# A change to a kernel

A Trainium2 kernel in raw Bass. Each change is traced through the code before it is run; then its result is given, and at the end why.

## The kernel

This version passes the check below. Parts that the changes do not touch are left out, as marked.

~~~python
from contextlib import ExitStack
import concourse.bass as bass
from concourse import mybir
ALU = mybir.AluOpType
ACT = mybir.ActivationFunctionType
AX = mybir.AxisListType
F32 = mybir.dt.float32
I32 = mybir.dt.int32
P = 128
# ... lines 10 to 16 stand in the diff
    GROUPS, _, FK, IMG2 = x_patches.shape
    SEQ = 2
    IMG = IMG2 // SEQ
    TXT = txt_t.shape[-1]
    T = 1 + IMG + TXT
    TOK = SEQ * T
    DM = out.shape[2]
    DC = DM // P
    DI = d_skip.shape[0] * d_skip.shape[1]
    CH = DI // P
    NQ = 4
    DQ = P // NQ
    J = P // DQ
    NI = a_log.shape[3]
    NS = NQ * NI
    UNITS = CH * NI
# ... lines 33 to 35 left out
    R = w_dt.shape[0]
    H = sw3.shape[0]
    BATCH = GROUPS * SEQ
    ROWS = BATCH * T
    XRING, SLOTS, HRING = 8, 2, 5
    LEAD = 4
# ... lines 42 to 52 stand in the diff
    out_rows = out.rearrange("b t d -> (b t) d")
    with ExitStack() as whole:
        def sem(name):
            return whole.enter_context(nc.semaphore(name))
        def sb_in(stack, name, shape, dt=F32):
            return stack.enter_context(nc.sbuf_tensor(name, shape, dt))
        psum = whole.enter_context(nc.psum_tensor("psum", [P, 8, 512], F32))
# ... lines 60 to 70 left out
        with ExitStack() as ctx:
            def sb(name, shape, dt=F32):
                return sb_in(ctx, name, shape, dt)
# ... lines 74 to 77 left out
            win = sb("win", [P, DC, 2 * DI])
# ... lines 79 to 96 left out
            ident = sb("ident", [P, P])
# ... lines 98 to 108 left out
            soft = sb("soft", [P, CH, TOK])
            xs = sb("xs", [P, 2, CH, TOK])
            sz = sb("sz", [P, 2, CH, TOK])
# ... lines 112 to 118 stand in the diff
            xr = sb("xr", [P, XRING, J, TOK])
            y = sb("y", [P, 2, CH, TOK])
            h2 = sb("h2", [P, 2, SEQ, DM])
            plus = sb("plus", [P, T])
            st2 = sb("st2", [P, SEQ, 6])
# ... lines 124 to 128 left out
            gate = sb("gate", [P, TOK])
# ... lines 130 to 136 stand in the diff
            gb = sb("gb", [P, 1 + E])
# ... lines 138 to 150 left out
            best = sb("best", [P, MT])
# ... lines 152 to 162 stand in the diff
            eb3_rows = sb("eb3_rows", [E, 2, DM])
            eb3r, eb3x = eb3_rows[:, 0], eb3_rows[:, 1]
            in_delta = delta4[:].rearrange("p h j c t -> p (h j c t)")
# ... lines 166 to 169 left out
            at = in_u[:, 0:2 * E * H].rearrange("p (m e h) -> p m e h", m=2, e=E)
            xm = in_u[:, 2 * E * H:2 * E * H + MT * DM].rearrange("p (m d) -> p m d", m=MT)
            in_ring = xr[:].rearrange("p k j t -> p (k j t)")
            a1 = in_ring[:, 0:MT * E * H].rearrange("p (m e h) -> p m e h", m=MT, e=E)
            zt = in_ring[:, MT * E * H:(MT + 2) * E * H].rearrange("p (m e t) -> p m e t", m=2, e=E)
# ... lines 175 to 180 stand in the diff
            YB, AB, BB, CB = 4, 5, 6, 7
            def slot(k):
                lo = (k % SLOTS) * 1024
# ... lines 184 to 189 stand in the diff
                    return soft[:].rearrange("p c t -> p (c t)")[:, 0:SEQ * DM].rearrange("p (s d) -> p s d", s=SEQ)
# ... lines 191 to 229 left out
            const_pool = sem("const_pool")
# ... lines 231 to 267 left out
            scattered = sem("scattered")
# ... lines 269 to 275 stand in the diff
            GATE_STEPS = 17
# ... lines 277 to 291 left out
            z_mm = sem("z_mm")
# ... lines 293 to 296 left out
            b_in = sem("b_in")
# ... lines 298 to 304 left out
            delta_done = sem("delta_done")
# ... lines 306 to 311 stand in the diff
            c_dve = sem("c_dve")
            c_pool = sem("c_pool")
            red_mm = sem("red_mm")
            y_done = sem("y_done")
            h2_mm = sem("h2_mm")
            h2_ev = sem("h2_ev")
# ... lines 318 to 342 left out
            const_loads = [
# ... lines 344 to 347 left out
                (b3[:], sb3.partition_broadcast(P)), (lng[:], s_ln_g), (lnb[:], s_ln_b),
            ]
# ... lines 350 to 356 stand in the diff
            def need(e, semaphore, value):
                if not isinstance(value, int) or value > 0:
                    e.wait_ge(semaphore, value)
            def runs(g):
                return not isinstance(g, int) or 0 <= g < GROUPS
            def over_steps(e, body, first=None, ready=None, later=None, last=None):
                for i in range(-2, GROUPS + 1):
# ... lines 364 to 370 left out
                        later()
# ... lines 372 to 381 stand in the diff
                    def load_patches(g):
# ... lines 383 to 390 left out
                    def keep_delta(g, half):
                        need(sp, delta_in[half], 16 * NQ * (g - 1))
                        rows = delta_scratch[g % 2, half].rearrange("j d (z t) -> (j d) z t", t=T)
# ... lines 394 to 396 left out
                    def spread(rows, dst, half, done):
                        for q in range(NQ):
# ... lines 399 to 405 stand in the diff
                        spread(u_scratch[g % 2, half], u4, half, u_in)
# ... lines 407 to 413 left out
                    def rows_out(buf, p, lo, done):
                        for q in range(NQ):
# ... lines 416 to 426 stand in the diff
                            sp.wait_ge(u_done, 1 + half)
                            keep_u(0, half)
                            spread_delta(0, half)
# ... lines 430 to 435 stand in the diff
# ... lines 436 to 441 left out
                    def body(i):
# ... lines 443 to 450 left out
# ... lines 451 to 459 stand in the diff
                        if runs(i + 1):
# ... lines 461 to 463 left out
                            for half in range(2):
                                sp.wait_ge(u_done, 2 * i + 3 + half)
# ... lines 466 to 488 left out
                    sp.wait_ge(const_pool, CONST_POOL)
                    for a in range(2):
# ... lines 491 to 496 stand in the diff
                        for dst, src in EW:
                            sp.dma_start(dst, src).then_inc(ew_in, 16)
                    def expert_biases():
# ... lines 500 to 505 stand in the diff
# ... lines 506 to 511 left out
                def _(pe):
# ... lines 513 to 530 left out
                    def center(g):
                        pe.wait_ge(img_done, g + 1)
                        pe.wait_ge(txt_in, 16 * SEQ * (g + 1))
                        for c in range(DC):
                            for k in range(DC):
                                mm = pe.matmul(pair(CB)[:, c], (cent_d if c == k else neg_mean)[:], h0[:, g % HRING, k],
                                               start=(k == 0), stop=(k == DC - 1))
                        mm.then_inc(cent_mm, 1)
                    def var(g):
                        pe.wait_ge(sq_done, g + 1)
                        for k in range(DC):
                            mm = pe.matmul(var_ps, mean_w[:], sq[:, k], start=(k == 0), stop=(k == DC - 1))
                        mm.then_inc(var_mm, 1)
                    def proj_x(g, p, half):
                        if half == 0:
                            pe.wait_ge(xh_done, g + 1)
                        elif runs(g - 4):
                            pe.wait_ge(x2t_ev, g - 3)
                        else:
                            need(pe, delta_done, 2 * g)
                        project(p, x_bank(half), 2 * half * P).then_inc(xi_mm, 1)
                    def convolve(g, half):
                        pe.wait_ge(xi_ev, 2 * g + 1 + half)
                        for c in range(2):
                            at = 2 * half + c
                            for t in range(TAPS):
                                mm = pe.matmul(conv_bank(half)[:, c].rearrange("p (s t) -> p s t", s=SEQ), conv_d[:, at, t],
                                               xi[:, at, :, t:t + T], start=(t == 0), stop=(t == TAPS - 1))
                        mm.then_inc(conv_mm, 1)
# ... lines 560 to 571 left out
                    def proj_bcdt(g, p):
                        if isinstance(g, int) and g == 0:
                            pe.wait_ge(const_in, CONST_IN)
                        pe.wait_ge(xs_done, 2 * g + 2)
                        for c in range(CH):
                            mm = pe.matmul(dbl_ps, wx[:, c], xs[:, p, c], start=(c == 0), stop=(c == CH - 1))
                        mm.then_inc(dbl_mm, 1)
# ... lines 579 to 589 left out
                    def reduce_states(i, k):
# ... lines 591 to 597 left out
                        for j in range(J):
# ... lines 599 to 604 stand in the diff
# ... lines 605 to 617 left out
                    def h2_turn(g):
# ... lines 619 to 623 left out
                        for k in range(DC):
                            for s in range(SEQ):
                                mm = pe.transpose(x2t_ps[:, k, s], h2n[0:T, s, k * P:(k + 1) * P], ident[0:T, 0:T])
                        mm.then_inc(x2t_mm, 1)
                    def ffn_in(g):
                        pe.wait_ge(x2t_ev, g + 1)
                        if g < GROUPS - 2:
# ... lines 631 to 637 stand in the diff
                                               start=(k == 0), stop=(k == DC - 1))
                        mm.then_inc(f12_mm, 1)
                    def v_center(g):
                        pe.wait_ge(v_done, g + 1)
                        if runs(g + 3):
                            pe.wait_ge(sz_done, 2 * g + 7)
                        elif g == GROUPS - 3:
                            pe.wait_ge(h2_ev, GROUPS)
                        pe.matmul(vc_ps(g), cent_h[:], vv_of(g), start=True, stop=True).then_inc(vc_mm, 1)
                    def v_var(g):
                        pe.wait_ge(vsq_done, g + 1)
                        pe.matmul(vvar_ps(g), mean_w[:], vsq[:], start=True, stop=True).then_inc(vvar_mm, 1)
# ... lines 650 to 659 left out
                    def bias_rows():
                        pe.wait_ge(ew_in, EW_IN)
                        pe.wait_ge(pool_c, 4)
                        pe.wait_ge(sz_done, 2 * GROUPS)
                        for x in range(E):
                            mm = pe.matmul(psum[0:E, CB, 0:DM], selb_e[:, x], e3[:, x], start=(x == 0), stop=(x == E - 1))
                        mm.then_inc(eb3_mm, 1)
                    def before_first():
# ... lines 668 to 672 left out
                        var(1)
                        for half in range(2):
# ... lines 675 to 680 stand in the diff
                        out_proj(GROUPS - 1)
                        h2_turn(GROUPS - 2)
                        v_center(GROUPS - 3)
# ... lines 684 to 686 left out
                    def body(i):
                        p = i % 2
                        if i == -1:
                            return before_first()
                        if i == GROUPS:
                            return after_last()
# ... lines 693 to 700 stand in the diff
                                tokens(i + 2, 1)
                            if k == 1 and runs(i + 1):
                                proj_bcdt(i + 1, 1 - p)
                            if k == 2 and runs(i + 2):
                                center(i + 2)
                            if k == 3 and runs(i - 3):
                                ffn_out(i - 3)
                            if k == 3 and runs(i + 1):
                                proj_delta(i + 1)
                            if k == 7 and runs(i - 1):
                                out_proj(i - 1)
                            if k == 6 and runs(i - 2):
                                h2_turn(i - 2)
                            if k == 9 and runs(i - 2):
                                ffn_in(i - 2)
                            if k == 9 and runs(i + 2):
                                convolve(i + 2, 0)
                            if k == 13 and runs(i + 1):
                                proj_z(i + 1, 1 - p, 0)
                            if k == 13 and runs(i + 1):
                                proj_z(i + 1, 1 - p, 1)
                            if k == 12 and runs(i + 2):
                                convolve(i + 2, 1)
                            if k == 7 and runs(i + 2):
                                proj_x(i + 2, p, 0)
                            if k == 5 and runs(i + 2):
                                var(i + 2)
                            if k == 7 and runs(i + 2):
                                proj_x(i + 2, p, 1)
                            if k == 1 and runs(i - 3):
                                v_var(i - 3)
                    def idle_turns(n):
                        for _ in range(n):
                            pe.matmul(psum[:, YB, 0:P], mean_w[:], mean_w[:], start=True, stop=True)
                    def first():
                        pe.wait_ge(const_pool, CONST_POOL)
# ... lines 737 to 761 left out
                    def turn_rows(m):
# ... lines 763 to 767 left out
                        mm.then_inc(xmt_mm, 1)
                    def gates(m):
# ... lines 770 to 772 left out
                        for k in range(DC):
                            mm = pe.matmul(psum[:, CB, m * (1 + E):(m + 1) * (1 + E)], xmt[:, k, m], gw[:, k],
# ... lines 775 to 785 stand in the diff
                            for k in range(DC):
                                mm = pe.matmul(psum[:, 2 * j + half, :], xmt[:, k, m],
                                               (e1, e2)[j][:, k, half * 512:(half + 1) * 512],
                                               start=(k == 0), stop=(k == DC - 1))
                        mm.then_inc(h12_mm, 1)
# ... lines 791 to 844 left out
                def _(act):
                    def exps(i, p, k):
                        c, n, v = k // NI, k % NI, UNITS * i + k
                        if k == 0:
# ... lines 849 to 864 stand in the diff
                        nc.scalar.activation(xh[:, p], pair(CB), ACT.Copy).then_inc(cent_done, 1)
                    def square(g):
                        nc.scalar.activation(sq[:], pair(CB), ACT.Square).then_inc(sq_done, 1)
                    def rstd_out(g):
# ... lines 869 to 871 left out
                        nc.scalar.activation(rstd_ps, lnv[:], ACT.Exp, scale=-0.5).then_inc(rstd_done, 1)
# ... lines 873 to 877 left out
                    def x_silu(g, p, half):
# ... lines 879 to 883 left out
                        ins.then_inc(xs_done, 1)
                    def z_silu(g, p, half):
                        act.wait_ge(z_mm, 2 * g + 1 + half)
                        need(act, y_done, CH // 2 * (g - 2) + half + 1)
                        nc.scalar.activation(sz[:, p, 2 * half:2 * half + 2], z_bank(half), ACT.Silu).then_inc(sz_done, 1)
# ... lines 889 to 894 stand in the diff
                        need(act, delta_done, 2 * g)
                        nc.scalar.activation(in_banks(soft), dt_banks, ACT.Abs).then_inc(abs_done, 2)
                    def softplus_exp(g):
                        act.wait_ge(abs_done, 2 * g + 2)
                        nc.scalar.activation(soft[:], soft[:], ACT.Exp, scale=-1.0).then_inc(spe_done, 1)
# ... lines 900 to 975 left out
                    def body(i):
# ... lines 977 to 981 left out
                        for k in range(UNITS):
                            if runs(i):
# ... lines 984 to 989 stand in the diff
# ... lines 990 to 1106 left out
                def _(dve):
# ... lines 1108 to 1121 stand in the diff
                                                cbc[:, p, k % NI].unsqueeze(1).to_broadcast([P, J, TOK]),
                                                ALU.mult).then_inc(c_dve, 1)
                    def y_out(g, p, half):
                        dve.wait_ge(red_mm, UNITS * g + 2 * NI * (half + 1))
                        need(dve, h2_mm, g - 1)
                        nc.vector.tensor_tensor(y[:, p, 2 * half:2 * half + 2], pair(YB), sz[:, p, 2 * half:2 * half + 2],
                                                ALU.mult).then_inc(y_done, 1)
# ... lines 1129 to 1149 left out
                    def delta_out(g):
                        dve.wait_ge(spl_done, g + 1)
                        need(dve, u_done, 2 * g)
                        for half in range(2):
                            dve.wait_ge(delta_out_s[half], 16 * (g + 2))
                        nc.vector.scalar_tensor_tensor(out=in_banks(delta), in0=dt_banks, scalar=0.0, in1=in_banks(soft),
                                                       op0=ALU.max, op1=ALU.add).then_inc(delta_done, 2)
                    def ln2_stats(g):
# ... lines 1158 to 1160 left out
                        ins.then_inc(st2_done, 1)
                    def ln2_ready(g):
                        dve.wait_ge(st2_done, g + 1)
                        need(dve, lv2_done, g)
                    def ln2_moments(g):
                        for s in range(SEQ):
# ... lines 1167 to 1175 stand in the diff
                        else:
                            ffn_free(dve, g)
                        nc.vector.scalar_tensor_tensor(out=vv_of(g), in0=f12_ps(g)[:, 1], scalar=b2[:, 0:1], in1=gate_of(g),
                                                       op0=ALU.add, op1=ALU.mult).then_inc(v_done, 1)
# ... lines 1180 to 1198 left out
                    def body(i):
# ... lines 1200 to 1202 left out
                            return before_first()
                        if i == GROUPS:
                            return after_last()
                        for k in range(UNITS):
                            if k == 1 and runs(i - 2):
# ... lines 1208 to 1233 stand in the diff
                        ins.then_inc(idx_step, 1)
                        dve.wait_ge(idx_step, count[0])
                    def rows():
# ... lines 1237 to 1399 left out
                def _(pool):
# ... lines 1401 to 1418 stand in the diff
                                                cbc[:, p, k % NI].unsqueeze(1).to_broadcast([P, J, TOK]),
                                                ALU.mult).then_inc(c_pool, 1)
                    def u_out(g, p):
                        pool.wait_ge(delta_done, 2 * g + 2)
                        if g == 0:
                            pool.wait_ge(u_done, 1)
                            nc.gpsimd.tensor_tensor(u[:, 2:], delta[:, 2:], xs[:, p, 2:], ALU.mult).then_inc(u_done, 1)
# ... lines 1426 to 1431 stand in the diff
                        nc.gpsimd.iota(prio_i[:], [[-1, E]], base=E, channel_multiplier=0).then_inc(pool_c, 1)
# ... lines 1433 to 1435 left out
                        nc.gpsimd.tensor_copy(selb_e[:].rearrange("p a b -> p (a b)")[:, 0:E * E:E + 1],
                                              selb[:].to_broadcast([P, E])).then_inc(pool_c, 1)
                        nc.gpsimd.tensor_copy(prio[:], prio_i[:]).then_inc(pool_c, 1)
                    def body(i):
                        p = i % 2
                        q = 1 - p
# ... lines 1442 to 1448 stand in the diff
# ... lines 1449 to 1453 left out
                    nc.gpsimd.memset(ident[:], 0.0).then_inc(const_pool, 1)
                    nc.gpsimd.memset(mean_w[:], 1.0 / DM).then_inc(const_pool, 1)
                    nc.gpsimd.memset(plus[:], 1.0).then_inc(const_pool, 1)
# ... lines 1457 to 1466 stand in the diff
                    pool.wait_ge(idx_step, IDX_STEPS)
                    pool.wait_ge(h2_out, 16 * GROUPS)
                    for m in range(MT):
                        nc.gpsimd.indirect_dma_start(out=hg[:, m], out_offset=None, in_=h2_scratch,
# ... lines 1471 to 1477 stand in the diff
# ... lines 1478 to 1506 left out
def kernel(**inputs):
# ... lines 1508 to 1514 left out
    B, C, HW, _ = a["x"].shape
    PATCH, SEQ = 16, 2
    S = HW // PATCH
    G = B // SEQ
    DM = a["tok_W"].shape[0]
    R = a["attn_W_dt"].shape[0]
    E, H, _ = a["ffn_ew1"].shape
# ... lines 1522 to 1526 left out
    NS = a["attn_A_log"].shape[1]
# ... lines 1528 to 1547 left out
    T = 1 + S * S + a["txt"].shape[1]
# ... lines 1549 to 1552 left out
~~~

## The check

Each version is built for the chip and then run in the instruction-level simulator with its race detector on. The run must end, and the outputs must be finite and agree with the reference within bounds. A version can fail by a data race, a semaphore race, a deadlock, NaN or inf, wrong values, a read of memory that it has not written, or a refusal by the build. The simulator fills memory that was never written with NaN and refuses most reads of bytes that still belong to an earlier tile.

## Change 1, to the kernel above

~~~diff
--- before.py
+++ after.py
@@ -10,7 +10,8 @@
 EPS = 1e-5
 BIG = 1e30
 A_TOP = -1e-26
-ON_POOL = (1, 3, 8, 10, 12, 14)
+TURNED = 0
+ON_POOL = ((2, 3, 4, 6, 8, 10, 11, 12, 14),)
 def fusion_kernel(nc, x_patches, txt_t, tok_w, tok_b, cls_t, pos_t, w_in, conv_w, conv_b, w_x, w_dt, b_dt,
                   a_log, d_skip, w_out, index_b, index_t, sw1, sb1, sw2, sb2, sw3, sb3, s_ln_g, s_ln_b,
                   gate_w, sg_b, eg_b, exp_bias, ew1, eb1, ew2, eb2, ew3, eb3, sel_ln_g, sel_ln_b, out):
@@ -42,11 +43,23 @@
     M = index_b.shape[0] * index_b.shape[1]
     MT = M // P
     E = gate_w.shape[2] - 1
-    ON_DVE = tuple(k for k in range(UNITS) if k not in ON_POOL)
-    N_DVE, N_POOL = len(ON_DVE), len(ON_POOL)
+    def on_pool(g):
+        return ON_POOL[g % len(ON_POOL)]
+    def pool_products(g, k):
+        return sum(len(on_pool(a)) for a in range(g)) + sum(x < k for x in on_pool(g))
+    def dve_products(g, k):
+        return UNITS * g + k - pool_products(g, k)
+    ALL_DVE = dve_products(GROUPS, 0)
+    MADE = NI - 1
+    def turned(k):
+        return k % NI == TURNED
+    def made(g, k):
+        return MADE * CH * g + MADE * (k // NI) + (k % NI) - (k % NI > TURNED)
+    ALL_MADE = made(GROUPS, 0)
     bc_scratch = nc.dram_tensor("bc_scratch", (2, 2 * NS, TOK), F32, kind="Internal").ap()
     u_scratch = nc.dram_tensor("u_scratch", (2, 2, J, DQ, 2 * TOK), F32, kind="Internal").ap()
     delta_scratch = nc.dram_tensor("delta_scratch", (2, 2, J, DQ, 2 * TOK), F32, kind="Internal").ap()
+    diag_scratch = nc.dram_tensor("diag_scratch", (2, T * (SEQ * NQ * T + 1)), F32, kind="Internal").ap()
     h2_scratch = nc.dram_tensor("h2_scratch", (ROWS, DM), F32, kind="Internal").ap()
     h2_groups = h2_scratch.rearrange("(g s t) d -> g t s d", s=SEQ, t=T)
     out_groups = out.rearrange("(g s) t d -> g t s d", s=SEQ)
@@ -112,7 +125,9 @@
             dbl = sb("dbl", [64, TOK])
             delta = sb("delta", [P, CH, TOK])
             u = sb("u", [P, CH, TOK])
-            bbc = sb("bbc", [P, 2, NI, TOK])
+            bbc = sb("bbc", [P, 2, MADE, TOK])
+            diag = sb("diag", [P, 2, SEQ, NQ, T])
+            ut = sb("ut", [P, CH, SEQ, P])
             cbc = sb("cbc", [P, 2, NI, TOK])
             delta4 = sb("delta4", [P, 2, J, 2, TOK])
             u4 = sb("u4", [P, 2, J, 2, TOK])
@@ -130,7 +145,6 @@
             vv = sb("vv", [P, TOK])
             vsq = sb("vsq", [P, TOK])
             ob = sb("ob", [P, SEQ, DM])
-            e1 = sb("e1", [P, DC, E * H])
             e2 = sb("e2", [P, DC, E * H])
             e3 = sb("e3", [P, E, DM])
             gw = sb("gw", [P, DC, 1 + E])
@@ -152,11 +166,11 @@
             hot = sb("hot", [P, MT, E])
             two = sb("two", [P, MT, 2])
             wts = sb("wts", [P, MT, 2])
-            est = sb("est", [P, MT, E, 6])
             emv = sb("emv", [P, MT, E, 2])
             eve = sb("eve", [P, MT, E])
             ers = sb("ers", [P, MT, E])
             ebs = sb("ebs", [P, MT, E])
+            e1 = win
             in_conv = conv_d[:].rearrange("p a b c -> p (a b c)")
             eb1b = in_conv[:, 0:E * H]
             eb2b = in_conv[:, E * H:2 * E * H]
@@ -175,6 +189,7 @@
             res = in_ring[:, (MT + 2) * E * H:(MT + 2) * E * H + MT * DM].rearrange("p (m d) -> p m d", m=MT)
             og = bbc[:].rearrange("p a n t -> p (a n t)")[:, 0:MT * DM].rearrange("p (m d) -> p m d", m=MT)
             xmt = cbc[:].rearrange("p a n t -> p (a n t)")[:, 0:DC * MT * P].rearrange("p (k m t) -> p k m t", k=DC, m=MT)
+            est = ut[:].rearrange("p c s t -> p (c s t)")[:, 0:MT * E * 6].rearrange("p (m e x) -> p m e x", m=MT, e=E)
             lnb_row = xr[:, 0, 3, 0:P]
             gw3 = xr[:, 1].rearrange("p j t -> p (j t)")[:, 0:DM]
             flat = psum[:].rearrange("p b t -> p (b t)")
@@ -184,6 +199,7 @@
                 return flat[:, lo:lo + UNIT]
             def pair(bank):
                 return psum[:, bank, 0:2 * TOK].rearrange("p (c t) -> p c t", c=2)
+            ut_ps = flat[0:T, 0:CH * SEQ * P].rearrange("p (c s d) -> p c s d", c=CH, s=SEQ)
             h2_ps = psum[0:T, AB, 0:SEQ * DM].rearrange("p (s d) -> p s d", s=SEQ)
             def h2_of(g):
                 if g == GROUPS - 1:
@@ -269,7 +285,7 @@
             GW = [(gw[:], gate_w), (gb[:, 0:1], sg_b.partition_broadcast(P)), (gb[:, 1:], eg_b.partition_broadcast(P)),
                   (xb[:], exp_bias.partition_broadcast(P)), (selg[:], sel_ln_g), (selb[:], sel_ln_b)]
             GW_IN = 16 * len(GW)
-            EW = [(e1[:], ew1), (e2[:], ew2), (e3[:], ew3)]
+            EW = [(e2[:], ew2), (e3[:], ew3)]
             EW_IN = 16 * len(EW)
             EB = [(eb1b, eb1.partition_broadcast(P)), (eb2b, eb2.partition_broadcast(P)), (eb3r, eb3)]
             EB_IN = 16 * len(EB)
@@ -306,6 +322,12 @@
             u_out_s = (sem("u_out_lo"), sem("u_out_hi"))
             delta_out_s = (sem("delta_out_lo"), sem("delta_out_hi"))
             u_done = sem("u_done")
+            ut_mm = sem("ut_mm")
+            ut_ev = sem("ut_ev")
+            diag_out = sem("diag_out")
+            diag_in = sem("diag_in")
+            bu_mm = sem("bu_mm")
+            e1_in = sem("e1_in")
             exp_done = sem("exp_done")
             dbu_done = sem("dbu_done")
             scan_done = sem("scan_done")
@@ -350,7 +372,8 @@
             TOKEN_IN = 16 * len(token_loads)
             CONV_IN = 16 * len(conv_loads)
             CONST_IN = 16 * len(const_loads)
-            CONST_POOL = 8
+            B_IN = 16 * NQ * (1 if TURNED in (0, NI - 1) else 2)
+            CONST_POOL = 9
             DVE_TOKENS = 3 + 2 * DC
             DVE_CONV = DVE_TOKENS + CH * TAPS
             CONST_DVE = DVE_CONV + 8 + CH
@@ -372,10 +395,17 @@
                     if i == GROUPS - 1 and last is not None:
                         last()
             def product_done(e, i, k):
-                if k in ON_POOL:
-                    e.wait_ge(c_pool, N_POOL * i + ON_POOL.index(k) + 1)
+                if k in on_pool(i):
+                    e.wait_ge(c_pool, pool_products(i, k) + 1)
                 else:
-                    e.wait_ge(c_dve, N_DVE * i + ON_DVE.index(k) + 1)
+                    e.wait_ge(c_dve, dve_products(i, k) + 1)
+            def slot_free(e, i, k):
+                back = (k - SLOTS) % UNITS
+                step = i if k >= SLOTS else i - 1
+                if step < 0 or back in on_pool(step):
+                    need(e, scan_done, UNITS * i + k - SLOTS + 1)
+                else:
+                    e.wait_ge(c_dve, dve_products(step, back) + 1)
             with nc.Block() as block:
                 @block.sync
                 def _(sp):
@@ -399,7 +429,7 @@
                             sp.dma_start(dst[q * DQ:(q + 1) * DQ, half].rearrange("p j c t -> p j (c t)"),
                                          rows.rearrange("j d x -> d j x")).then_inc(done[half], 16)
                     def half_free(g, half):
-                        need(sp, dbu_done, UNITS * (g - 1) + UNITS // 2 * (half + 1))
+                        need(sp, dbu_done, made(g - 1, UNITS // 2 * (half + 1)))
                         need(sp, exp_done, UNITS * (g - 1) + UNITS // 2 * (half + 1))
                     def spread_u(g, half):
                         sp.wait_ge(u_out_s[half], 16 * (g + 1))
@@ -416,11 +446,34 @@
                             rows = bc_scratch[p, lo + q * NI:lo + (q + 1) * NI].rearrange("n t -> (n t)")
                             sp.dma_start(buf[q * DQ:(q + 1) * DQ, p].rearrange("p n t -> p (n t)"),
                                          rows.partition_broadcast(DQ)).then_inc(done, 16)
+                    def b_rows_out(p):
+                        for q in range(NQ):
+                            for lo, hi, at in ((0, TURNED, 0), (TURNED + 1, NI, TURNED)):
+                                if lo < hi:
+                                    rows = bc_scratch[p, q * NI + lo:q * NI + hi].rearrange("n t -> (n t)")
+                                    sp.dma_start(bbc[q * DQ:(q + 1) * DQ, p, at:at + hi - lo].rearrange("p n t -> p (n t)"),
+                                                 rows.partition_broadcast(DQ)).then_inc(b_in, 16)
+                    def diag_flat(g):
+                        return diag_scratch[g % 2, 0:SEQ * NQ * T * T].rearrange("(t x) -> t x", t=T)
+                    def diag_keep(g):
+                        need(sp, diag_in, 16 * (g - 1))
+                        if g == 0:
+                            sp.wait_ge(diag_out, 32)
+                        lines = diag_scratch[g % 2].rearrange("(t x) -> t x", t=T)[:, 0:SEQ * NQ * T]
+                        spots = lines.rearrange("t (s q z) -> q s t z", s=SEQ, q=NQ)[:, :, :, 0]
+                        for s in range(SEQ):
+                            sp.dma_start(spots[:, s], dbl[TURNED:NS:NI, s * T:(s + 1) * T],
+                                         allow_slow_non_contiguous=True).then_inc(diag_out, 16)
+                    def diag_load(g):
+                        sp.wait_ge(diag_out, 16 * SEQ * (g + 2))
+                        need(sp, bu_mm, CH * (g - 1))
+                        sp.dma_start(diag[0:T, g % 2].rearrange("p s q t -> p (s q t)"), diag_flat(g)).then_inc(diag_in, 16)
                     def before_first():
                         sp.wait_ge(dbl_ev, 1)
                         sp.dma_start(bc_scratch[0], dbl[0:2 * NS, :]).then_inc(bc_out, 16)
+                        diag_keep(0)
                         sp.wait_ge(bc_out, 16)
-                        rows_out(bbc, 0, 0, b_in)
+                        b_rows_out(0)
                         for half in range(2):
                             sp.wait_ge(delta_done, 1 + half)
                             keep_delta(0, half)
@@ -430,6 +483,7 @@
                             spread_u(0, half)
                             if half == 0:
                                 rows_out(cbc, 0, NS, c_in)
+                                diag_load(0)
                         sp.wait_ge(tok_mm, 2)
                         load_patches(2)
                         sp.wait_ge(cent_mm, 2)
@@ -451,9 +505,11 @@
                         if runs(i + 1):
                             sp.wait_ge(dbl_ev, i + 2)
                             sp.dma_start(bc_scratch[p], dbl[0:2 * NS, :]).then_inc(bc_out, 16)
+                            diag_keep(i + 1)
                             sp.wait_ge(bc_out, 16 * (i + 2))
-                            rows_out(bbc, p, 0, b_in)
+                            b_rows_out(p)
                             rows_out(cbc, p, NS, c_in)
+                            diag_load(i + 1)
                         if runs(i - 3):
                             sp.wait_ge(o_done, i - 2)
                             sp.dma_start(out_groups[i - 3], ob[0:T]).then_inc(out_out, 16)
@@ -491,6 +547,7 @@
                         for half in range(2):
                             sp.dma_start(delta_scratch[a, half].rearrange("j d x -> (j d) x"),
                                          delta[:, 2 * half:2 * half + 2].rearrange("p c t -> p (c t)")).then_inc(delta_out_s[half], 16)
+                        sp.dma_start(diag_flat(a), diag[0:T, 0].rearrange("p s q t -> p (s q t)")).then_inc(diag_out, 16)
                     def experts():
                         for dst, src in GW:
                             sp.dma_start(dst, src).then_inc(gw_in, 16)
@@ -500,6 +557,8 @@
                         sp.wait_ge(conv_mm, 2 * GROUPS)
                         for dst, src in EB:
                             sp.dma_start(dst, src).then_inc(eb_in, 16)
+                        sp.wait_ge(z_mm, 2 * GROUPS)
+                        sp.dma_start(e1[:], ew1).then_inc(e1_in, 16)
                     over_steps(sp, body, None, None, experts, expert_biases)
                     sp.wait_ge(out_out, 16 * (GROUPS - 2))
                     for g in (GROUPS - 2, GROUPS - 1):
@@ -599,6 +658,29 @@
                             mm = pe.matmul(y_ps[j * DQ:(j + 1) * DQ], fold[:], xr[:, k % XRING, j],
                                            start=False, stop=(n == NI - 1))
                         mm.then_inc(red_mm, 1)
+                    def turn_u(g):
+                        pe.wait_ge(u_done, 2 * g + 2)
+                        slot_free(pe, g, TURNED)
+                        for c in range(CH):
+                            for s in range(SEQ):
+                                mm = pe.transpose(ut_ps[:, c, s], u[:, c, s * T:(s + 1) * T], ident[:])
+                        mm.then_inc(ut_mm, 1)
+                    def times_b(i, k):
+                        c = k // NI
+                        pe.wait_ge(ut_ev, i + 1)
+                        pe.wait_ge(diag_in, 16 * (i + 1))
+                        slot_free(pe, i, k)
+                        lo = (k % SLOTS) * 1024
+                        for j in range(J):
+                            for s in range(SEQ):
+                                a = lo + j * TOK + s * T
+                                cut = min(T, 512 - a % 512)
+                                for x, z in ((0, cut), (cut, T)):
+                                    for q in range(NQ):
+                                        if x < z:
+                                            mm = pe.matmul(flat[q * DQ:(q + 1) * DQ, a + x:a + z], ut[0:T, c, s, j * DQ:(j + 1) * DQ],
+                                                           diag[0:T, i % 2, s, q, x:z], start=True, stop=True)
+                        mm.then_inc(bu_mm, 1)
                     def out_proj(g):
                         pe.wait_ge(y_done, CH // 2 * (g + 1))
                         if runs(g + 2):
@@ -631,7 +713,7 @@
                             pe.wait_ge(h2_ev, g + 2)
                         else:
                             pe.wait_ge(scan_done, UNITS * GROUPS)
-                            pe.wait_ge(c_dve, N_DVE * GROUPS)
+                            pe.wait_ge(c_dve, ALL_DVE)
                         for a in range(2):
                             for k in range(DC):
                                 mm = pe.matmul(f12_ps(g)[:, a], w12[:, k, a * H:(a + 1) * H], x2t[:, k].rearrange("p s t -> p (s t)"),
@@ -675,6 +757,8 @@
                             proj_x(1, 1, half)
                         for half in range(2):
                             convolve(1, half)
+                        turn_u(0)
+                        times_b(0, TURNED)
                         for half in range(2):
                             proj_z(0, 0, half)
                     def after_last():
@@ -693,8 +777,18 @@
                         for k in range(UNITS):
                             if i == GROUPS - 1 and k == 13:
                                 bias_rows()
+                            if k == 1 and runs(i):
+                                times_b(i, 4)
+                            if k == 5 and runs(i):
+                                times_b(i, 8)
+                            if k == 9 and runs(i):
+                                times_b(i, 12)
+                            if k == 14 and runs(i + 1):
+                                times_b(i + 1, 0)
                             if runs(i):
                                 reduce_states(i, k)
+                            if k == 13 and runs(i + 1):
+                                turn_u(i + 1)
                             if k == 0 and runs(i - 3):
                                 v_center(i - 3)
                             if k == 0 and runs(i + 2):
@@ -775,11 +869,13 @@
                                            start=(k == 0), stop=(k == DC - 1))
                         mm.then_inc(gate_mm, 1)
                     def hidden(m, j):
+                        if m == 0 and j == 0:
+                            pe.wait_ge(e1_in, 16)
                         if m >= 1:
                             pe.wait_ge(a_done, 2 * m - 1 + j)
                         elif j == 0:
                             pe.wait_ge(scan_done, UNITS * GROUPS)
-                            pe.wait_ge(c_dve, N_DVE * GROUPS)
+                            pe.wait_ge(c_dve, ALL_DVE)
                         else:
                             pe.wait_ge(o_done, GROUPS)
                         for half in range(2):
@@ -849,16 +945,20 @@
                             act.wait_ge(delta_in[0], 16 * NQ * (i + 1))
                         if k == UNITS // 2:
                             act.wait_ge(delta_in[1], 16 * NQ * (i + 1))
-                        back = (k - SLOTS) % UNITS
-                        step = i if k >= SLOTS else i - 1
-                        if back in ON_POOL:
-                            need(act, scan_done, v - SLOTS + 1)
+                        if turned(k):
+                            need(act, red_mm, v - XRING + 1)
+                            to = xr[:, k % XRING].rearrange("p j t -> p (j t)")
                         else:
-                            need(act, c_dve, N_DVE * step + ON_DVE.index(back) + 1)
+                            slot_free(act, i, k)
+                            to = slot(k)
                         for j in range(J):
-                            ins = nc.scalar.activation(slot(k)[:, j * TOK:(j + 1) * TOK], delta4[:, c // 2, j, c % 2], ACT.Exp,
+                            ins = nc.scalar.activation(to[:, j * TOK:(j + 1) * TOK], delta4[:, c // 2, j, c % 2], ACT.Exp,
                                                        scale=a_neg[:, c, j, n:n + 1])
                         ins.then_inc(exp_done, 1)
+                    def ut_copy(g):
+                        act.wait_ge(ut_mm, g + 1)
+                        need(act, bu_mm, CH * g)
+                        nc.scalar.activation(ut[0:T], ut_ps, ACT.Copy).then_inc(ut_ev, 1)
                     def center_out(g, p):
                         act.wait_ge(cent_mm, g + 1)
                         need(act, z_mm, 2 * g - 2)
@@ -889,6 +989,7 @@
                     def dbl_copy(g):
                         act.wait_ge(dbl_mm, g + 1)
                         need(act, bc_out, 16 * g)
+                        need(act, diag_out, 16 * SEQ * (g + 1) if g else 0)
                         nc.scalar.activation(dbl[0:2 * NS + R, :], dbl_ps, ACT.Copy).then_inc(dbl_ev, 1)
                     def softplus_abs(g):
                         act.wait_ge(dt_mm, 2 * g + 2)
@@ -984,6 +1085,8 @@
                                 exps(i, p, k)
                             if k == WINDOW:
                                 window(i, p)
+                            if k == 0 and runs(i):
+                                ut_copy(i)
                             if k == 2 and runs(i - 3):
                                 v_square(i - 3)
                             if k == 5 and runs(i - 3):
@@ -1108,14 +1211,19 @@
                     def scan(i, k):
                         v = UNITS * i + k
                         dve.wait_ge(exp_done, v + 1)
-                        dve.wait_ge(dbu_done, v + 1)
                         x = xr[:, k % XRING].rearrange("p j t -> p (j t)")
-                        nc.vector.tensor_tensor_scan(x if k in ON_POOL else slot(k), slot(k), x, 0.0,
+                        decay, added = slot(k), x
+                        if turned(k):
+                            dve.wait_ge(bu_mm, CH * i + k // NI + 1)
+                            decay, added = x, slot(k)
+                        else:
+                            dve.wait_ge(dbu_done, made(i, k) + 1)
+                        nc.vector.tensor_tensor_scan(x if k in on_pool(i) else slot(k), decay, added, 0.0,
                                                      ALU.mult, ALU.add).then_inc(scan_done, 1)
                     def times_c(i, p, k):
-                        if k in ON_POOL:
+                        if k in on_pool(i):
                             return
-                        if k == ON_DVE[0]:
+                        if dve_products(i, k) == dve_products(i, 0):
                             dve.wait_ge(c_in, 16 * NQ * (i + 1))
                         dve.wait_ge(scan_done, UNITS * i + k + 1)
                         nc.vector.tensor_tensor(xr[:, k % XRING], slot(k).rearrange("p (j t) -> p j t", j=J),
@@ -1167,9 +1275,13 @@
                             ins = nc.vector.bn_aggr(mv2[0:T, s], st2[0:T, s])
                         ins.then_inc(mv2_done, 1)
                     def ffn_gate(g):
+                        ffn_first(g)
+                        ffn_second(g)
+                    def ffn_first(g):
                         dve.wait_ge(fs_done, g + 1)
                         nc.vector.scalar_tensor_tensor(out=gate_of(g), in0=f12_ps(g)[:, 0], scalar=b1[:, 0:1], in1=gate_of(g),
                                                        op0=ALU.add, op1=ALU.mult).then_inc(gate_done, 1)
+                    def ffn_second(g):
                         dve.wait_ge(gate_done, g + 1)
                         if g < GROUPS - 2:
                             need(dve, f3_mm, g)
@@ -1208,26 +1320,28 @@
                                 ln2_ready(i - 2)
                             if runs(i):
                                 scan(i, k)
+                            if k == 0 and runs(i - 2):
+                                ln2_moments(i - 2)
+                            if k == 1 and runs(i - 1):
+                                y_out(i - 1, q, 1)
                             if k == 3 and runs(i + 2):
                                 image_tokens(i + 2)
-                            if k == 1 and runs(i - 1):
-                                y_out(i - 1, q, 1)
+                            if k == 7 and runs(i + 1):
+                                delta_out(i + 1)
                             if k == 9 and runs(i + 2):
                                 normalize(i + 2, p)
-                            if k == 7 and runs(i + 1):
-                                delta_out(i + 1)
+                            if k == 11 and runs(i):
+                                y_out(i, p, 0)
+                            if k == 15 and runs(i - 2):
+                                ffn_first(i - 2)
                             if runs(i):
                                 times_c(i, p, k)
-                            if k == 0 and runs(i - 2):
-                                ln2_moments(i - 2)
-                            if k == 15 and runs(i - 2):
-                                ffn_gate(i - 2)
                             if k == 4 and runs(i - 3):
                                 v_norm(i - 3)
+                            if k == 15 and runs(i - 2):
+                                ffn_second(i - 2)
                             if k == 15 and runs(i - 1):
                                 ln2_stats(i - 1)
-                            if k == 10 and runs(i):
-                                y_out(i, p, 0)
                     count = [0]
                     def index(ins):
                         count[0] += 1
@@ -1401,18 +1515,20 @@
                     def dbu(i, p, k):
                         c, n, v = k // NI, k % NI, UNITS * i + k
                         if k == 0:
-                            pool.wait_ge(b_in, 16 * NQ * (i + 1))
+                            pool.wait_ge(b_in, B_IN * (i + 1))
                             pool.wait_ge(u_in[0], 16 * NQ * (i + 1))
                         if k == UNITS // 2:
                             pool.wait_ge(u_in[1], 16 * NQ * (i + 1))
                         if isinstance(i, int) and i == 0 and k == 0:
                             pool.wait_ge(const_pe, 1)
+                        if turned(k):
+                            return
                         need(pool, red_mm, v - XRING + 1)
                         nc.gpsimd.tensor_tensor(xr[:, k % XRING], u4[:, c // 2, :, c % 2],
-                                                bbc[:, p, n].unsqueeze(1).to_broadcast([P, J, TOK]),
+                                                bbc[:, p, n - (n > TURNED)].unsqueeze(1).to_broadcast([P, J, TOK]),
                                                 ALU.mult).then_inc(dbu_done, 1)
                     def times_c(i, p, k):
-                        if k == ON_POOL[0]:
+                        if k == on_pool(i)[0]:
                             pool.wait_ge(c_in, 16 * NQ * (i + 1))
                         pool.wait_ge(scan_done, UNITS * i + k + 1)
                         nc.gpsimd.tensor_tensor(xr[:, k % XRING], xr[:, k % XRING],
@@ -1426,6 +1542,7 @@
                             return
                         for half in range(2):
                             need(pool, u_out_s[half], 16 * g)
+                        pool.wait_ge(ut_mm, g)
                         nc.gpsimd.tensor_tensor(u[:], delta[:], xs[:, p], ALU.mult).then_inc(u_done, 2)
                     def expert_constants():
                         nc.gpsimd.memset(half_neg[:], -0.5).then_inc(pool_c, 1)
@@ -1442,7 +1559,7 @@
                         if i == 6:
                             expert_constants()
                         for k in range(UNITS):
-                            if runs(i) and k in ON_POOL:
+                            if runs(i) and k in on_pool(i):
                                 times_c(i, p, k)
                             if k + LEAD < UNITS:
                                 if runs(i):
@@ -1457,10 +1574,11 @@
                     nc.gpsimd.memset(delta[:], BIG).then_inc(const_pool, 1)
                     nc.gpsimd.memset(xi[:], 0.0).then_inc(const_pool, 1)
                     nc.gpsimd.memset(eps[:], EPS).then_inc(const_pool, 1)
-                    pool.wait_ge(const_pool, 6)
+                    nc.gpsimd.memset(diag[:, 0], 0.0).then_inc(const_pool, 1)
+                    pool.wait_ge(const_pool, 7)
                     nc.gpsimd.affine_select(out=ident[:], in_=ident[:], compare_op=ALU.not_equal, fill=1.0, base=0,
                                             pattern=[[-1, P]], channel_multiplier=1).then_inc(const_pool, 1)
-                    pool.wait_ge(const_pool, 7)
+                    pool.wait_ge(const_pool, 8)
                     nc.gpsimd.tensor_copy(plus[0:T], ident[0:T, 0:T]).then_inc(const_pool, 1)
                     over_steps(pool, body)
                     pool.wait_ge(exp_done, UNITS * GROUPS)
@@ -1471,7 +1589,7 @@
                                                      in_offset=bass.IndirectOffsetOnAxis(ap=row_i[:, m:m + 1], axis=0)
                                                      ).then_inc(hg_in[m], 16)
                     def shared_rows():
-                        pool.wait_ge(dbu_done, UNITS * GROUPS)
+                        pool.wait_ge(dbu_done, ALL_MADE)
                         pool.wait_ge(out_out, 16 * GROUPS)
                         for m in range(MT):
                             nc.gpsimd.indirect_dma_start(out=og[:, m], out_offset=None, in_=out_rows,
~~~

### Trace

1. Hunks in order.
 - `ON_POOL` becomes nested, and `on_pool`, `pool_products`, `dve_products`, `made`, `turned` and `diag_scratch` are new.
 - `bbc` shrinks to 3 rows; `diag` and `ut` are new. `e1` aliases `win`, `est` aliases `ut`, and `ut_ps` lies on banks 0-1.
 - New semaphores are `ut_mm`, `ut_ev`, `diag_out`, `diag_in`, `bu_mm` and `e1_in`. `CONST_POOL` goes to 9, and `B_IN` and `slot_free` appear.
 - SP gets `b_rows_out`, `diag_keep`, `diag_load`, zeroing DMAs and a late `e1` load.
 - PE gets `turn_u`, `times_b` and an `e1_in` wait.
 - ACT exponentials of turned units go to `xr`; `ut_copy` and a `dbl_copy` wait are added.
 - DVE `scan` swaps operands for turned units. `y_out` moves to k=11, other calls are reordered, and `ffn_gate` is split.
 - Pool skips turned `dbu`, `u_out` waits on `ut_mm`, and one memset is added.

2. Sizes. NI=4, CH=4 and UNITS=16 fit the literals `times_b(i, 4)`, 8 and 12. Turned units are 0, 4, 8 and 12, all in slot 0. `ut_ps` has 4·2·128 = 1024 floats, exactly slot 0. SBUF loses `e1` and two TOK rows of `bbc` and gains 4 KiB of `ut` plus 4·TOK floats of `diag`. `hidden` reads two halves of 512, so `e1` is 1024 wide per DC and drops 8 KiB at DC=2. The total shrinks.

3. Does the diagonal land correctly? With X = SEQ·NQ·T, a spot is at t·(X+1) + s·NQ·T + q·T. Seen through `diag_flat` this is row t, column (s, q, t). The largest offset is (T-1)·X + 8T - 1, below T·X. Source rows `TURNED:NS:NI` are 0, 4, 8, 12, that is q·NI. The zeroing DMAs fill both scratch halves from `diag[0:T, 0]`, and `diag_keep(0)` waits for 32. The off-diagonal zeros stay.

4. Product. Output partition q·DQ+d, column j·TOK+s·T+t, gets the sum over t' of ut[t', j·DQ+d]·diag[t', t], which is u·B. That is the layout of `u4` times `bbc`. `cut` splits at each 512-float bank edge, and every piece is a single start/stop group, so a cleared written-bit loses no partial sum. The stationary and moving operands are both in SBUF on partitions 0:T, and the output starts at 0, 32, 64 or 96.

5. Counts. `diag_out` is 32 after zeroing and 32(g+2) after `diag_keep(g)`; `diag_load(g)` waits 16·2·(g+2). For g ≥ 1 `dbl_copy(g)` waits 32(g+1), so all previous `diag_keep` reads of `dbl` are over. `diag_load(g)` waits `bu_mm` 4(g-1), the end of group g-2. Could two loads share `diag_in` in flight? `diag_load(g+1)` follows `dbl_ev`, which follows `proj_bcdt(g+1)` on PE, and PE had by then passed `times_b(g,0)` with `diag_in` 16(g+1). They never overlap.

6. `const_pool`: six memsets plus `diag` make 7, `affine_select` 8, the copy 9. This agrees with the waits 7 and 8 and with `CONST_POOL = 9`. For TURNED=0, `b_rows_out` issues only the range (1,4), four DMAs, so `B_IN` = 64. `made(i,1)+1` = 12i+1, `made(i,8)` = 12i+6 and `made(i,16)` = 12i+12 match three products per channel. `dbu` reads row n-1, as loaded.

7. Slot 0 at the group border. `turn_u(i+1)` calls `slot_free` with back=14, on the pool, so it waits `scan_done` 16i+15. ACT copies after `ut_mm`, and `times_b(i+1,0)` writes after `ut_ev`. `exp(2)` waits for `c_dve` of product 0. `times_b(i,4)`, 8 and 12 wait for scans 2, 6 and 10. No bank is touched by two engines unordered.

8. `xr`. ACT writes for a turned unit after `red_mm` v-7, the reduction of v-8. The scan uses it as decay; unit 0 writes back to its slot, and units 4, 8 and 12 scan in place into `xr`. `times_c` waits on that scan in either case.

9. `u` and `ut`. Pool `u_out(g)` waits `ut_mm` g, after `turn_u(g-1)`. `ut_copy(g)` waits `bu_mm` 4g. `est` is used only after the scans, of which each turned one waited `bu_mm`.

10. PE stalls, body i. At k=5 it waits for scan 6: `exp(6)` needs scan 4, whose `times_b` ran at k=1. Reducing unit 8 needs the half-0 `y_out`, now at DVE k=11. Scan 11 needs `dbu` 11 (red 16i+4) and product 9 on DVE; scan 8 uses `times_b` from k=5. At k=9 PE waits for scan 10, already passed. At k=13 `turn_u` waits for scan 14, whose `dbu` needs red 16i+7. At k=14 `times_b(i+1,0)` waits for ACT's next body: `exp(i,15)` needs DVE product 13, and `exp(i+1,0)` needs red 16i+9. No printed cycle.

11. Start-up. PE runs `turn_u(0)`, `times_b(0, TURNED)`, then `proj_z(0)`. `times_b` needs `ut_copy(0)`, in ACT's body(0) at k=0. Would ACT wait for `z_mm` earlier? Then the two would hang. Likewise at k=13 `turn_u` precedes `proj_z`, and it needs `exp(i,14)`. The positions of `z_silu` and the value of `WINDOW` are left out, so this cannot be closed from the printed lines. Both insertions put the turn before `proj_z`, which is consistent with a silu window after `ut_copy`, but that is an inference.

12. `e1` in `win`: SP waits `z_mm` 2·GROUPS, and `proj_x` precedes it in PE order. The Trainium skill's tensor-engine page says matmuls complete in program order. `hidden` waits `e1_in` 16 before the first read. `EW_IN` follows its list. `og` needs MT·DM ≤ 6·TOK; MT is not printed, though the cut is small.

13. `bbc[p]` is rewritten after `dbl_ev` i+2. That follows `reduce_states(i,1)` on PE, hence scan(i,1) and `dbu_done` 12i+1, so every product of group i-1 is made. `ffn_second` still waits `gate_done`.

14. Weighing. Layout, counts and buffer reuse all close. The riskiest new access is the transposed `u` over slot 0, closed by `slot_free(pe, g, TURNED)` and `act.wait_ge(ut_mm, g + 1)`. What remains is a possible start-up deadlock in unprinted ACT lines. The forecast is a pass, with deadlock as the main alternative.

Verdict before the run: it passes the check (chance of passing: 72 in 100).

### Result

The version failed with a data race.

~~~text
RaceCondition: Single-core race (core 0)
READ(st2) without proper synchronization with prior op WRITE(st2) which is DVE instruction #116, but this READ is only synchronized with DVE instructions through #115.
Prior Instruction I-19171 : DVE BNStats wait:S[h2_ev]>=1 out=[dt.float32@st2_set:[[12, 114], [1, 6]]] in=[dt.float32@h2_set:[[1024, 114], [1, 256]]] 
Current Instruction I-19176 : DVE BNStatsAggregate out=[dt.float32@mv2_set:[[4, 114], [1, 2]]] in=[dt.float32@st2_set:[[12, 114], [1, 6]]] 
~~~

## Trying a fix

The message names a read of `st2` by a `BNStatsAggregate` (I-19176), unordered with the write by `BNStats`, DVE instruction #116 (I-19171), whose `h2_ev` wait for 1 points to group 0. `ln2_stats(i - 1)` ends body i at k=15. In body i+1 the aggregate of that group runs at k=0, while `ln2_ready`, which waits for `st2_done`, stands at k=1. Before the change `times_c(i, p, 0)` came between: its wait on `scan_done` for `UNITS * i + 1` covered a scan queued behind `BNStats`. The change moved `ln2_moments` above `times_c`, and `scan(i, 0)` waits only on other engines, so that cover went. A repair can supply `st2_done` g+1 before the aggregate. Calling `ln2_ready(i - 2)` there keeps the new order and also covers `lv2_done`. The other printed moved calls carry their own waits, `ffn_second` on `gate_done` among them.

~~~diff
--- before.py
+++ after.py
@@ -1322,4 +1322,5 @@
                                 scan(i, k)
                             if k == 0 and runs(i - 2):
+                                ln2_ready(i - 2)
                                 ln2_moments(i - 2)
                             if k == 1 and runs(i - 1):
~~~

The wait for `st2_done` i-1 is raised by the last `BNStats` of group i-2, already queued on DVE, so it must end and orders both statistics before the aggregates. The added `lv2_done` wait asks for group i-3, which likely is finished before `exp_done` lets scan 0 run, so a new deadlock is unlikely. No count or space changes. The main risk is a second fault in later bodies or in the expert phase, which this run never reached. Chance of passing: 77 in 100.

The patched version passed the check.

The run confirms that the added `ln2_ready(i - 2)` removes the reported race, and that this order ends with correct outputs (the patched version was not run on a chip). It is a true wait on the producer, and no part of the change is given up. The `lv2_done` wait was not tested apart. The call kept at `k == 1` repeats waits already met and could go. Linking the `h2_ev` wait to group 0 rests on left-out lines.

## Why change 1 failed

The rule that decides comes from the message: order in the DVE queue alone does not synchronise a read with an earlier DVE write. Before the change, the wait of DVE product 0 on its own scan protected the statistics. The Trainium skill's VectorE page agrees that the DRAIN does not make a same-engine read-after-write safe, but reports that one intervening DVE op removed the staleness. A scan intervenes here, so a chip would probably not have shown the fault.

The trace in hindsight. No step visited the fault. Step 1 recorded only "other calls are reordered", and step 13 looked at `ffn_second` alone. The moved call of `ln2_moments` was never compared with the unchanged `if k == 1 and runs(i - 2):` above `ln2_ready(i - 2)`. It was silently assumed that a move within one in-order queue changes nothing. Step 14 is therefore false where it says that buffer reuse closes and that only a possible start-up deadlock remains: the read of `st2` was open too.

Step 11 left a start-up deadlock open. The patched version changes nothing on PE or ACT and ran to its end, so the start-up order and the turns before `proj_z` do complete.

Step 2 miscounts `diag`: `[P, 2, SEQ, NQ, T]` is 8·TOK floats per partition, not 4·TOK. With T = 114 from the message, `ut` and `diag` add 11,392 bytes, while `e1` and the `bbc` rows free 10,016. "The total shrinks" would then need more than 1,376 bytes from `est`, which the printed lines do not show. The build accepted the version, so this was not the fault. The counts of steps 3, 5 and 6 hold.

To carry over. When a call moves within its own engine's queue, find which wait ordered it after the producer of each operand and after the last use of what it overwrites, including waits owned by neighbouring calls such as a product waiting on a scan. If the move crosses such a wait, check that another one still gives the same order.
